# A change to a kernel

A Trainium2 kernel in raw Bass. Each change is traced through the code before it is run; then its result is given, and at the end why.

## The inputs

The reference program's inputs, by name, type and shape:

~~~text
r_dense_t: float32 [512, 256]
ids: int32 [512, 26]
tbl_0: float32 [1250, 64]
tbl_1: float32 [1000, 64]
tbl_2: float32 [12500, 64]
tbl_3: float32 [1000, 64]
tbl_4: float32 [1250, 64]
tbl_5: float32 [125000, 64]
tbl_6: float32 [1000, 64]
tbl_7: float32 [1000, 64]
tbl_8: float32 [1250, 64]
tbl_9: float32 [1250, 64]
tbl_10: float32 [125000, 64]
tbl_11: float32 [1250, 64]
tbl_12: float32 [1250, 64]
tbl_13: float32 [125000, 64]
tbl_14: float32 [12500, 64]
tbl_15: float32 [12500, 64]
tbl_16: float32 [1000, 64]
tbl_17: float32 [12500, 64]
tbl_18: float32 [1000, 64]
tbl_19: float32 [1000, 64]
tbl_20: float32 [12500, 64]
tbl_21: float32 [1000, 64]
tbl_22: float32 [12500, 64]
tbl_23: float32 [12500, 64]
tbl_24: float32 [1250, 64]
tbl_25: float32 [1250, 64]
W_top1: float32 [768, 512]
b_top1: float32 [512]
W_top2: float32 [512, 256]
b_top2: float32 [256]
W_top3: float32 [256, 1]
L0_rec_Wd: float32 [128, 256]
L0_rec_gd: float32 [128]
L0_rec_bd: float32 [128]
L0_rec_Ws: float32 [128, 64]
L0_rec_gs: float32 [128]
L0_rec_bs: float32 [128]
L0_rec_Wsi: float32 [32, 26]
L0_rec_gsi: float32 [32]
L0_rec_bsi: float32 [32]
L0_rec_Wl: float32 [512, 528]
L0_rec_gl: float32 [512]
L0_rec_bl: float32 [512]
~~~

## The kernel

This version passes the check below. Parts that the changes do not touch are left out, as marked.

~~~python
from contextlib import ExitStack
import numpy as np
import concourse.bass as bass
from concourse import mybir
ALU = mybir.AluOpType
ACT = mybir.ActivationFunctionType
AX = mybir.AxisListType
F32 = mybir.dt.float32
BF16 = mybir.dt.bfloat16
I32 = mybir.dt.int32
P = 128
EPS = 1e-5
B = 512
NT = 26
D = 64
E = 128
PR = 32
NI = PR + 1
DD = 256
MD = 512
USED = 384
H1, H2 = 512, 256
TILES = B // P
CH = NT * P // P
PAIRS = CH // 2
PERIOD = CH // 2
SPC = 6
SPB = 512 // PR
BANKS = P // SPB
J, G = 4, P // 4
IW = PR + 2
NZ = IW - 1
QA, QB = 4, 9
SUM_SLOT = divmod(1, QB)
DENSE_SUM_SLOT = divmod(NZ, QB)
CONST_SLOT = divmod(NZ + 1, QB)
GZ = 8
ZSTEPS = G // GZ
PARTS = 3
LAG_TURN, LAG_EMBED, LAG_PROJECT, LAG_SUM_BANK, LAG_NORM_BANK, LAG_Z, LAG_COPY_Z = 0, 1, 3, 4, 5, 6, 7
LAG_INTERACT, LAG_NORM_OUT, LAG_TURN_OUT = (8, 9), 9, 10
LAG_LAYER_1, LAG_LAYER_2 = (11, 12), 13
DENSE_AT = (2, 4, 5)
FOLD_AT = 5
FOLD_STEPS = -(-9 // 2)
DK, HK, ZK = DD // P, H1 // P, USED // P
CONSTS = {"ws": 2 * E, "gs": E, "wsi_t": PR, "wsi_rows": PERIOD * PR, "row_sample": PERIOD * SPC, "part_masks": 2 * PARTS, "bs": E, "eye": P, "gd": 1, "bd": 1,
          "gsi_p": 1, "gsi_q": QB, "bsi_col": P, "gl": ZK, "bl": ZK, "b1": HK, "b2": H2 // P, "w3": H2 // P}
VOCAB = [1250, 1000, 12500, 1000, 1250, 125000, 1000, 1000, 1250, 1250, 125000, 1250, 1250,
         125000, 12500, 12500, 1000, 12500, 1000, 1000, 12500, 1000, 12500, 12500, 1250, 1250]
def chunk_samples(c):
    return P * c // NT, (P * c + P - 1) // NT
def bank_pieces(k):
    half, kb = divmod(k, BANKS // 2)
    pieces = []
    for c in range(PERIOD):
        s0, s1 = chunk_samples(c)
        a, b = max(s0, SPB * kb), min(s1, SPB * kb + SPB - 1)
        if a <= b:
            pieces.append((half * PERIOD + c, a - s0, a - SPB * kb, b - a + 1))
    return pieces
def bank_after(u):
    return [k for k in range(BANKS) if bank_pieces(k)[-1][0] // 2 == u]
def z_after(u):
    return [k // 2 for k in bank_after(u) if k % 2]
def lagged(i, t, lag, own, before):
    if t >= lag:
        return [(i, t - lag)] if own else []
    return [(i - 1, t - lag + PAIRS)] if before else []
def behind(tile, n, depth):
    return not (isinstance(tile, int) and n < depth)
def build(nc, rows_at, tables, consts, dense, wl_slots, bsi_fold, w1, w2, y_out):
    with ExitStack() as ctx:
        def sb(name, shape, dt=F32):
            return ctx.enter_context(nc.sbuf_tensor(name, shape, dt))
        def psum(name, shape):
            return ctx.enter_context(nc.psum_tensor(name, shape, F32))
        def sem(name):
            return ctx.enter_context(nc.semaphore(name))
        consts_sb = sb("consts_sb", [P, sum(CONSTS.values())])
        def const(name, rows=P):
            names = list(CONSTS)
            at = sum(CONSTS[k] for k in names[:names.index(name)])
            return consts_sb[0:rows, at:at + CONSTS[name]]
# ... lines 85 to 93 left out
        b1_sb, b2_sb, w3_sb = const("b1"), const("b2"), const("w3")
        rows_sb = sb("rows_sb", [P, 2, TILES * CH], I32)
        row_index = sb("row_index", [P, (TILES + 1) * CH], I32)
        tile_index = sb("tile_index", [P, CH], I32)
        ws_mean = sb("ws_mean", [P, 2])
        ws_c = sb("ws_c", [P, 2, E])
# ... lines 100 to 105 left out
        sc_sb = sb("sc_sb", [PARTS * PARTS, PR])
        bs_parts = sb("bs_parts", [PARTS * PARTS, E], BF16)
        sc_parts = sb("sc_parts", [PARTS * PARTS, PR], BF16)
        split_hi = sb("split_hi", [PARTS * PARTS, 2, PARTS, E], BF16)
        split_f = sb("split_f", [PARTS * PARTS, 2, 4, E])
        gsi_pq = sb("gsi_pq", [P, QB])
        bsi_fold_sb = sb("bsi_fold_sb", [P, QB, P])
        sum_raw = sb("sum_raw", [PR, MD])
        ones_e = sb("ones_e", [P, PR])
        dense_sum = sb("dense_sum", [P, TILES, J, G])
        wl_sb = sb("wl_sb", [P, QB, MD])
        w1_sb = sb("w1_sb", [P, ZK + DK, H1])
        w2_sb = sb("w2_sb", [P, HK, H2])
        eps_sb = sb("eps_sb", [P, 1])
        warm_sb = sb("warm_sb", [P, 1])
        dense_wd = sb("dense_wd", [P, DK, B + E])
        dense_sb, wd_sb = dense_wd[:, :, 0:B], dense_wd[:, :, B:B + E]
        x_stats = sb("x_stats", [P, TILES, 6])
        x_mv = sb("x_mv", [P, TILES, 2])
        x_std = sb("x_std", [P, TILES])
        x_rstd = sb("x_rstd", [P, TILES])
        x_hat = sb("x_hat", [P, TILES, E])
        x_t = sb("x_t", [P, TILES, G, J])
        emb = sb("emb", [P, CH, D])
        emb_t = sb("emb_t", [P, PAIRS, P])
        sq_junk = sb("sq_junk", [P, 2, E])
        y_var = sb("y_var", [P, CH])
        y_std = sb("y_std", [P, CH])
        y_rstd = sb("y_rstd", [P, CH])
        y_norm = sb("y_norm", [P, CH, E])
        proj_sq = sb("proj_sq", [P, 2, SPB * PR])
        p_var = sb("p_var", [P, BANKS, SPB])
# ... lines 138 to 140 left out
        z_jp = sb("z_jp", [P, QA, G, QB])
        z_qp = sb("z_qp", [P, J, G, QB])
# ... lines 143 to 154 left out
        ps_z = psum("ps_z", [P, 512])
        ps_m = psum("ps_m", [P, 512])
        def y_bank(u):
            return ps_m[:, 0:2 * E].rearrange("p (r e) -> p r e", r=2) if u == PAIRS - 1 else ps_y[u % 2][:]
# ... lines 159 to 161 left out
        wl_loaded = sem("wl_loaded")
        top_loaded = sem("top_loaded")
        index_ready = sem("index_ready")
# ... lines 165 to 176 left out
        x_ready = sem("x_ready")
        gathered = [sem(f"gathered{c}") for c in range(CH)]
        pair_turned = sem("pair_turned")
        pair_copied = sem("pair_copied")
        pair_embedded = sem("pair_embedded")
# ... lines 182 to 187 left out
        p_var_ready = sem("p_var_ready")
        p_std_ready = sem("p_std_ready")
        p_rstd_ready = sem("p_rstd_ready")
        p_hat_ready = sem("p_hat_ready")
        dense_summed = sem("dense_summed")
        sums_folded = sem("sums_folded")
        const_folded = sem("const_folded")
        z_ready = sem("z_ready")
        z_copied = sem("z_copied")
        z_moved = sem("z_moved")
        sums_taken = sem("sums_taken")
        x_summed = sem("x_summed")
        z_regrouped = sem("z_regrouped")
        m_free = sem("m_free")
        o_ready = sem("o_ready")
        o_stats_ready = sem("o_stats_ready")
        o_mv_ready = sem("o_mv_ready")
        o_std_ready = sem("o_std_ready")
        o_rstd_ready = sem("o_rstd_ready")
        o_hat_ready = sem("o_hat_ready")
        o_turned = sem("o_turned")
        z_t_ready = sem("z_t_ready")
        h1_summed = sem("h1_summed")
        h1_ready = sem("h1_ready")
        h2_summed = sem("h2_summed")
        h2_ready = sem("h2_ready")
        y_summed = sem("y_summed")
        y_stored = sem("y_stored")
        DS_ROWS = slice(PR * DENSE_SUM_SLOT[0], PR * DENSE_SUM_SLOT[0] + PR)
        HALVES = ((0, 7), (7, PAIRS))
        block = ctx.enter_context(nc.Block())
        @block.sync
        def _(sp):
            sp.dma_start(rows_sb[:], rows_at).then_inc(rows_loaded, 16)
            sp.dma_start(consts_sb[:], consts).then_inc(consts_loaded, 16)
            sp.dma_start(dense_wd[:], dense).then_inc(x_loaded, 16)
            sp.wait_ge(pair_turned, 2)
            sp.dma_start(wl_sb[:], wl_slots).then_inc(wl_loaded, 16)
            sp.dma_start(bsi_fold_sb[:], bsi_fold).then_inc(wl_loaded, 16)
            sp.dma_start(w1_sb[:], w1).then_inc(top_loaded, 16)
            sp.dma_start(w2_sb[:], w2).then_inc(top_loaded, 16)
            sp.wait_ge(m_free, TILES + 2)
            sp.dma_start(y_out, y_sb[:].rearrange("p a b c -> p (a b c)")).then_inc(y_stored, 16)
            sp.wait_ge(y_stored, 16)
        @block.gpsimd
        def _(pool):
            halves = pool.alloc_register("halves")
            pool.reg_mov(halves, 1)
            def gather():
                for c in range(CH):
                    for half, (lo, hi) in enumerate(HALVES):
                        if c == 2 * lo:
                            pool.wait_ge(index_ready, halves)
                            pool.reg_add(halves, halves, 1)
                    pool.indirect_dma_start(
                        out=emb[:, c, :], out_offset=None, in_=tables,
                        in_offset=bass.IndirectOffsetOnAxis(
                            ap=tile_index[:, c:c + 1], axis=0),
                    ).then_inc(gathered[c], 16)
            with pool.Fori(0, TILES):
                gather()
        @block.scalar
        def _(act):
            def std_dense():
                act.wait_ge(x_stats_ready, TILES)
                nc.scalar.activation(x_std[:].rearrange("p (t a) -> p t a", a=1), x_mv[:, :, 1:2], ACT.Sqrt,
                                     bias=eps_sb[:, 0:1]).then_inc(x_std_ready, 1)
            def scale_dense():
                act.wait_ge(x_turned, 1)
                for t in range(TILES):
                    nc.scalar.activation(x_t[:, t].rearrange("p g j -> p j g"),
                                         ps_z[:, t * P:(t + 1) * P].rearrange("p (j g) -> p j g", j=J),
                                         ACT.Identity, bias=bd_sb[:, 0:1], scale=gd_sb[:, 0:1]
                                         ).then_inc(x_ready, 1)
            def copy_pair(i, t):
                n = PAIRS * i + t
                act.wait_ge(pair_turned, n + 1)
                if behind(i, t, 4):
                    act.wait_ge(pair_embedded, n - 3)
                nc.scalar.copy(emb_t[:, t, :], ps_t[t % 2][:]).then_inc(pair_copied, 1)
            def square_pair(i, t):
                n = PAIRS * i + t
                act.wait_ge(pair_embedded, n + 1)
                for r in range(2):
                    nc.scalar.activation(sq_junk[:, r, :], y_bank(t)[:, r, :], ACT.Square,
                                         scale=float(E) ** -0.5,
                                         accum_out=y_var[:, 2 * t + r:2 * t + r + 1]
                                         ).then_inc(y_squared, 1)
                act.wait_ge(y_squared, 2 * n + 2)
                if behind(i, t, 4):
                    act.wait_ge(y_rstd_ready, n - 3)
                nc.scalar.activation(y_std[:, 2 * t:2 * t + 2], y_var[:, 2 * t:2 * t + 2], ACT.Sqrt,
                                     bias=eps_sb[:, 0:1]).then_inc(y_std_ready, 1)
            def square_bank(i, k):
                m = BANKS * i + k
                act.wait_ge(bank_projected, m + 1)
                if behind(i, k, 2):
                    act.wait_ge(p_var_ready, m - 1)
                nc.scalar.activation(proj_sq[:, k % 2, :], ps_p[k % 2][:], ACT.Square,
                                     scale=float(PR) ** -0.5).then_inc(bank_squared, 1)
            def std_bank(i, k):
                m = BANKS * i + k
                act.wait_ge(p_var_ready, m + 1)
                if behind(i, k, 4):
                    act.wait_ge(p_rstd_ready, m - 3)
                nc.scalar.activation(p_std[:, k, :], p_var[:, k, :], ACT.Sqrt,
                                     bias=eps_sb[:, 0:1]).then_inc(p_std_ready, 1)
            def std_out(i):
                act.wait_ge(o_mv_ready, i + 1)
                nc.scalar.activation(o_std[:], o_mv[:, 1:2], ACT.Sqrt,
                                     bias=eps_sb[:, 0:1]).then_inc(o_std_ready, 1)
            def scale_z(i):
                act.wait_ge(o_turned, i + 1)
                for c in range(ZK):
                    nc.scalar.activation(z_t[:, c, :], ps_m[:, c * P:(c + 1) * P], ACT.Identity,
                                         bias=bl_sb[:, c:c + 1], scale=gl_sb[:, c:c + 1]
                                         ).then_inc(z_t_ready, 1)
            def relu_1(i):
                act.wait_ge(h1_summed, i + 1)
                for c in range(HK):
                    nc.scalar.activation(h1_t[:, c, :], ps_m[:, c * P:(c + 1) * P], ACT.Relu,
                                         bias=b1_sb[:, c:c + 1]).then_inc(h1_ready, 1)
            def relu_2(i):
                act.wait_ge(h2_summed, i + 1)
                for c in range(H2 // P):
                    nc.scalar.activation(h2_t[:, c, :], ps_m[:, c * P:(c + 1) * P], ACT.Relu,
                                         bias=b2_sb[:, c:c + 1]).then_inc(h2_ready, 1)
            def copy_y(i):
                act.wait_ge(y_summed, i + 1)
                nc.scalar.copy(y_sb[0:1, bass.ds(i, 1)].rearrange("p a g j -> p a j g"),
                               ps_m[0:1, 0:P].rearrange("p (a j g) -> p a j g", a=1, j=J)
                               ).then_inc(m_free, 1)
            def step(i, t, own, before):
                for tile, u in lagged(i, t, LAG_TURN, own, before):
                    copy_pair(tile, u)
                for tile, u in lagged(i, t, LAG_EMBED, own, before):
                    square_pair(tile, u)
                for tile, u in lagged(i, t, LAG_NORM_BANK, own, before):
                    for k in bank_after(u):
                        std_bank(tile, k)
                for tile, u in lagged(i, t, LAG_SUM_BANK, own, before):
                    for k in bank_after(u):
                        square_bank(tile, k)
                for lag, work in ((LAG_NORM_OUT, std_out), (LAG_TURN_OUT, scale_z), (LAG_LAYER_1[-1], relu_1),
                                  (LAG_LAYER_2, relu_2), (LAG_LAYER_2, copy_y)):
                    for tile, u in lagged(i, t, lag, own, before):
                        if u == PAIRS - 1:
                            work(tile)
            act.wait_ge(eps_ready, 1)
            nc.scalar.activation(warm_sb[:], eps_sb[:], ACT.Sqrt)
            for t in range(PAIRS):
                step(0, t, True, False)
                if t == DENSE_AT[0]:
                    std_dense()
                if t == DENSE_AT[1]:
                    scale_dense()
            with act.Fori(1, TILES) as i:
                for t in range(PAIRS):
                    step(i, t, True, True)
            for t in range(PAIRS):
                step(TILES, t, False, True)
        @block.vector
        def _(dve):
            chain = [0]
            def link(ins):
                chain[0] += 1
                ins.then_inc(dve_prep, 1)
                dve.wait_ge(dve_prep, chain[0])
# ... lines 356 to 358 left out
            link(nc.vector.tensor_tensor(row_index[:, 0:TILES * CH], rows_sb[:, 0, :], rows_sb[:, 1, :], ALU.add))
            nc.vector.tensor_copy(tile_index[:], row_index[:, 0:CH]).then_inc(index_ready, len(HALVES))
            nc.vector.memset(z_jp[:, QA - 1, :, NZ - (QA - 1) * QB:QB], 1.0)
            nc.vector.memset(items[:, :, 1], 1.0)
# ... lines 363 to 382 left out
            def place_wsi(k):
                lo = bank_pieces(k - 1)[-1][0] + 1 if k else 0
                hi = bank_pieces(k)[-1][0] + 1
                blocks = slice(SPC * lo, SPC * hi)
                nc.vector.tensor_tensor(
                    wsi_c[:, blocks, :].rearrange("p (c s) q -> p c s q", s=SPC),
                    wsi_rows[:, lo:hi, :].rearrange("p c (s q) -> p c s q", s=1).broadcast_to(
                        [P, hi - lo, SPC, PR]),
                    row_sample[:, blocks].rearrange("p (c s q) -> p c s q", s=SPC, q=1).broadcast_to(
                        [P, hi - lo, SPC, PR]), ALU.mult).then_inc(wsi_placed, 1)
            def split_bias():
                sides = ((bs_sb, bs_parts, E), (sc_sb, sc_parts, PR))
                rest, total = [bs_sb, sc_sb[:]], [None, None]
                for q in range(PARTS):
# ... lines 397 to 399 left out
                    for side, (_, dst, n) in enumerate(sides):
# ... lines 401 to 409 left out
                        else:
                            last = nc.vector.scalar_tensor_tensor(out=into, in0=hi, scalar=mask, in1=total[side],
                                                                  op0=ALU.mult, op1=ALU.add)
                        total[side] = into
                    link(last)
                nc.vector.tensor_copy(wsit_mean[:], wsit_mean[:]).then_inc(weights_ready, 1)
            def dense_stats():
                dve.wait_ge(x_projected, 1)
                for t in range(TILES):
                    nc.vector.bn_stats(x_stats[:, t, :], ps_m[:, t * E:(t + 1) * E]).then_inc(x_counted, 1)
                for t in range(TILES):
                    dve.wait_ge(x_counted, t + 1)
                    nc.vector.bn_aggr(x_mv[:, t, :], x_stats[:, t, :]).then_inc(x_stats_ready, 1)
            def dense_norm():
                dve.wait_ge(x_std_ready, 1)
                nc.vector.reciprocal(x_rstd[:], x_std[:]).then_inc(x_rstd_ready, 1)
                dve.wait_ge(x_rstd_ready, 1)
                for t in range(TILES):
                    nc.vector.tensor_scalar(x_hat[:, t, :], ps_m[:, t * E:(t + 1) * E], x_mv[:, t, 0:1],
                                            x_rstd[:, t:t + 1], ALU.subtract, ALU.mult).then_inc(x_hat_ready, 1)
            def sum_dense():
                dve.wait_ge(dense_summed, 1)
                nc.vector.tensor_copy(dense_sum[DS_ROWS].rearrange("p t j g -> p (t j g)"), ps_z[DS_ROWS]
                                      ).then_inc(x_summed, 1)
                dve.wait_ge(x_summed, 1)
            def take_sums():
                dve.wait_ge(wl_loaded, 32)
                link(nc.vector.tensor_scalar(gsi_pq[:], gsi_q_sb[:], gsi_p_sb[:, 0:1], None, ALU.mult))
                link(nc.vector.tensor_scalar(bsi_col_sb[:], bsi_col_sb[:], float(E) / 2, None, ALU.mult))
                dve.wait_ge(sums_folded, 1)
                link(nc.vector.tensor_copy(sum_raw[:], ps_m[0:PR, :]))
                scale_wl((SUM_SLOT[1], DENSE_SUM_SLOT[1], CONST_SLOT[1]))
                (qa, qb) = SUM_SLOT
                nc.vector.tensor_scalar(wl_sb[PR * qa:PR * qa + PR, qb, :], sum_raw[:], gsi_p_sb[0:PR, 0:1],
                                        None, ALU.mult)
                nc.vector.tensor_copy(wl_sb[DS_ROWS, DENSE_SUM_SLOT[1], :], ps_m[DS_ROWS]
                                      ).then_inc(sums_taken, 1)
            def scale_wl(slots):
                for qb in slots:
                    last = nc.vector.tensor_scalar(wl_sb[:, qb, :], wl_sb[:, qb, :], gsi_pq[:, qb:qb + 1], None,
                                                   ALU.mult)
                link(last)
            def take_const():
                dve.wait_ge(const_folded, 1)
                nc.vector.tensor_copy(wl_sb[DS_ROWS, CONST_SLOT[1], :], ps_m[DS_ROWS]).then_inc(m_free, 1)
            def norm_pair(i, t):
                n = PAIRS * i + t
# ... lines 457 to 470 left out
            def sum_bank(i, k):
                m = BANKS * i + k
                dve.wait_ge(bank_squared, m + 1)
                if behind(i, k, 4):
                    dve.wait_ge(p_std_ready, m - 3)
                nc.vector.tensor_reduce(p_var[:, k, :],
                                        proj_sq[:, k % 2, :].rearrange("p (s q) -> p s q", q=PR),
                                        AX.X, ALU.add).then_inc(p_var_ready, 1)
            def norm_bank(i, k):
# ... lines 480 to 482 left out
                s = k // 2
                if s >= ZSTEPS // 2:
                    dve.wait_ge(z_ready, ZSTEPS * i + 1)
                elif behind(i, s, ZSTEPS):
                    dve.wait_ge(z_ready, ZSTEPS * (i - 1) + s + 1)
                if k % 2 == 0:
                    nc.vector.tensor_copy(
                        items[:, k * SPB:(k + 2) * SPB, 0],
                        x_t[:, bass.ds(i, 1), s * GZ:(s + 1) * GZ].rearrange("p a g j -> p (a g j)"))
                dve.wait_ge(p_rstd_ready, m + 1)
                nc.vector.tensor_tensor(
                    items[:, k * SPB:(k + 1) * SPB, 2:IW], ps_p[k % 2][:].rearrange("p (s q) -> p s q", q=PR),
                    p_rstd[:, k, :].rearrange("p (s q) -> p s q", q=1).broadcast_to([P, SPB, PR]),
                    ALU.mult).then_inc(p_hat_ready, 1)
            def copy_z(i, s):
                dve.wait_ge(z_ready, ZSTEPS * i + s + 1)
                if s == 0 and behind(i, s, ZSTEPS):
                    dve.wait_ge(z_regrouped, 2 * i)
                z = ps_z[:, 0:GZ * NZ].rearrange("p (g q) -> p g q", q=NZ)
                full = (QA - 1) * QB
                nc.vector.tensor_copy(z_jp[:, 0:QA - 1, s * GZ:(s + 1) * GZ, :],
                                      z[:, :, 0:full].rearrange("p g (a b) -> p a g b", b=QB))
                nc.vector.tensor_copy(z_jp[:, QA - 1, s * GZ:(s + 1) * GZ, 0:NZ - full],
                                      z[:, :, full:NZ]).then_inc(z_copied, 1)
            def regroup_z(i, half):
                groups = slice(half * G // 2, (half + 1) * G // 2)
                dve.wait_ge(z_copied, ZSTEPS * i + ZSTEPS // 2 * (half + 1))
                for j in range(J):
                    for qa in range(QA):
                        nc.vector.tensor_copy(z_qp[PR * qa:PR * qa + PR, j, groups, :],
                                              z_jp[PR * j:PR * j + PR, qa, groups, :]
                                              ).then_inc(z_moved, 1)
                dve.wait_ge(z_moved, J * QA * (2 * i + half + 1))
                nc.vector.tensor_copy(z_qp[DS_ROWS, :, groups, DENSE_SUM_SLOT[1]],
                                      dense_sum[DS_ROWS, bass.ds(i, 1), :, groups].rearrange("p a j g -> p (a j) g")
                                      ).then_inc(z_regrouped, 1)
            def norm_out(i):
                dve.wait_ge(o_ready, i + 1)
                nc.vector.bn_stats(o_stats[:], ps_m[:]).then_inc(o_stats_ready, 1)
                counted = i + 1 if isinstance(i, int) else dve.snap(i + 1)
                dve.wait_ge(o_stats_ready, 1)
                dve.wait_ge(o_stats_ready, counted)
                nc.vector.bn_aggr(o_mv[:], o_stats[:]).then_inc(o_mv_ready, 1)
                dve.wait_ge(o_std_ready, i + 1)
                nc.vector.reciprocal(o_rstd[:], o_std[:]).then_inc(o_rstd_ready, 1)
                dve.wait_ge(o_rstd_ready, i + 1)
                nc.vector.tensor_scalar(o_hat[:], ps_m[:, 0:USED], o_mv[:, 0:1], o_rstd[:, 0:1],
                                        ALU.subtract, ALU.mult).then_inc(o_hat_ready, 1)
            def renew_index(i, half):
                lo, hi = HALVES[half]
                dve.wait_ge(pair_turned, PAIRS * i + hi)
                nc.vector.tensor_copy(tile_index[:, 2 * lo:2 * hi],
                                      row_index[:, bass.ds((i + 1) * CH + 2 * lo, 2 * (hi - lo))]
                                      ).then_inc(index_ready, 1)
            def step(i, t, own, before):
                for tile, u in lagged(i, t, LAG_EMBED, own, before):
                    for half, (lo, hi) in enumerate(HALVES):
                        if u == hi - 1:
                            renew_index(tile, half)
                    norm_pair(tile, u)
                for tile, u in lagged(i, t, LAG_NORM_BANK, own, before):
                    for k in bank_after(u):
                        norm_bank(tile, k)
                for tile, u in lagged(i, t, LAG_SUM_BANK, own, before):
                    for k in bank_after(u):
                        sum_bank(tile, k)
                for tile, u in lagged(i, t, LAG_COPY_Z, own, before):
                    for s in z_after(u):
                        copy_z(tile, s)
                        if s % 2:
                            regroup_z(tile, s // 2)
                for tile, u in lagged(i, t, LAG_NORM_OUT, own, before):
                    if u == PAIRS - 1:
                        norm_out(tile)
            for t in range(PAIRS):
                if t == LAG_NORM_BANK + 1:
                    dve.wait_ge(x_ready, TILES)
                step(0, t, True, False)
                if t == LAG_EMBED:
                    split_bias()
# ... lines 563 to 572 left out
                if t == FOLD_AT + FOLD_STEPS + 1:
                    plain = [qb for qb in range(QB)
                             if qb not in (SUM_SLOT[1], DENSE_SUM_SLOT[1], CONST_SLOT[1])]
                    scale_wl(plain)
# ... lines 577 to 580 left out
            for t in range(PAIRS):
                step(TILES, t, False, True)
        @block.tensor
        def _(pe):
            pe.wait_ge(weights_ready, 1)
            nc.tensor.matmul(ps_m[0:PARTS * PARTS, 0:PR], ones_sb[:], wsit_c[:],
                             start=True, stop=True).then_inc(sc_summed, 1)
            def project_dense():
                pe.wait_ge(x_loaded, 16)
                pe.wait_ge(m_free, 1)
                for t in range(TILES):
                    for c in range(DK):
                        mm = nc.tensor.matmul(ps_m[:, t * E:(t + 1) * E], dense_sb[:, c, t * P:(t + 1) * P],
                                              wd_sb[:, c, :], start=(c == 0), stop=(c == DK - 1))
                mm.then_inc(x_projected, 1)
            def turn_dense():
                pe.wait_ge(x_hat_ready, TILES)
                for t in range(TILES):
                    mm = nc.tensor.transpose(ps_z[:, t * P:(t + 1) * P], x_hat[:, t, :], eye_sb[:])
                mm.then_inc(x_turned, 1)
            def sum_dense():
                pe.wait_ge(x_ready, TILES)
                nc.tensor.matmul(ps_z[DS_ROWS], ones_e[:], x_t[:].rearrange("p t g j -> p t j g"),
                                 start=True, stop=True).then_inc(dense_summed, 1)
            def turn_pair(i, t):
                n = PAIRS * i + t
                for c in (2 * t, 2 * t + 1):
                    pe.wait_ge(gathered[c], 16 * (i + 1))
                if behind(i, t, 2):
                    pe.wait_ge(pair_copied, n if t == 0 else n - 1)
                nc.tensor.transpose(ps_t[t % 2][:], emb[:, 2 * t:2 * t + 2, :].rearrange("p a b -> p (a b)"),
                                    eye_sb[:]).then_inc(pair_turned, 1)
            def embed_pair(i, t):
                n = PAIRS * i + t
                pe.wait_ge(pair_copied, n + 1)
                if t == PAIRS - 1:
                    pe.wait_ge(m_free, i + 2)
                elif behind(i, t, 2):
                    pe.wait_ge(y_normed, 2 * (n - 2 if t < 2 else n - 1))
                nc.tensor.matmul(y_bank(t), emb_t[:, t, :], ws_c[:], start=True, stop=True
                                 ).then_inc(pair_embedded, 1)
            def project_bank(i, k):
                m = BANKS * i + k
                pieces = bank_pieces(k)
                pe.wait_ge(y_normed, CH * i + pieces[-1][0] + 1)
                if isinstance(i, int) and i == 0 and k < BANKS // 2:
                    pe.wait_ge(wsi_placed, k + 1)
                if behind(i, k, 2):
                    pe.wait_ge(p_hat_ready, m - 1)
                out = ps_p[k % 2][:].rearrange("p (s q) -> p s q", q=PR)
                nc.tensor.matmul(out, bs_parts[:], sc_parts[:].rearrange("p (s q) -> p s q", s=1).broadcast_to(
                    [PARTS * PARTS, SPB, PR]), start=True, stop=True, skip_group_check=True)
                for c, b0, o0, nb in pieces:
                    mm = nc.tensor.matmul(out[:, o0:o0 + nb, :], y_norm[:, c, :],
                                          wsi_c[:, SPC * (c % PERIOD) + b0:SPC * (c % PERIOD) + b0 + nb, :],
                                          start=False, stop=True, skip_group_check=True)
                mm.then_inc(bank_projected, 1)
            def z_step(i, s):
                pe.wait_ge(p_hat_ready, BANKS * i + 2 * s + 2)
                if behind(i, s, 1):
                    pe.wait_ge(z_copied, ZSTEPS * i + s)
                for g in range(GZ):
                    for j in range(J):
                        b = J * (s * GZ + g) + j
                        mm = nc.tensor.matmul(ps_z[PR * j:PR * j + PR, g * NZ:(g + 1) * NZ],
                                              items[:, b, 2:IW], items[:, b, 0:NZ], start=True, stop=True)
                mm.then_inc(z_ready, 1)
            def fold_sums(qb):
                if qb == 0:
                    pe.wait_ge(wl_loaded, 32)
                mm = nc.tensor.matmul(ps_m[:], bsi_fold_sb[:, qb, :], wl_sb[:, qb, :],
                                      start=(qb == 0), stop=(qb == QB - 1))
                if qb == QB - 1:
                    mm.then_inc(sums_folded, 1)
            def fold_const():
                pe.wait_ge(sums_taken, 1)
                nc.tensor.matmul(ps_m[:], bsi_col_sb[:], sum_raw[:], start=True, stop=True
                                 ).then_inc(const_folded, 1)
            def interact(i, part):
                if part == 0:
                    pe.wait_ge(z_regrouped, 2 * (i + 1))
                n = -(-QB // len(LAG_INTERACT))
                for q in range(n * part, min(n * part + n, QB)):
                    mm = nc.tensor.matmul(ps_m[:], z_qp[:, :, :, q].rearrange("p j g -> p (j g)"),
                                          wl_sb[:, q, :], start=(q == 0), stop=(q == QB - 1))
                if q == QB - 1:
                    mm.then_inc(o_ready, 1)
            def turn_out(i):
                pe.wait_ge(o_hat_ready, i + 1)
                for c in range(ZK):
                    mm = nc.tensor.transpose(ps_m[:, c * P:(c + 1) * P], o_hat[:, c * P:(c + 1) * P], eye_sb[:])
                mm.then_inc(o_turned, 1)
            def layer_1(i, part):
                if part == 0:
                    pe.wait_ge(z_t_ready, ZK * (i + 1))
                n = HK // len(LAG_LAYER_1)
                for m in range(n * part, n * part + n):
                    for c in range(ZK + DK):
                        rhs = z_t[:, c, :] if c < ZK else dense_sb[:, c - ZK, bass.ds(i * P, P)]
                        mm = nc.tensor.matmul(ps_m[:, m * P:(m + 1) * P], w1_sb[:, c, m * P:(m + 1) * P], rhs,
                                              start=(c == 0), stop=(c == ZK + DK - 1))
                if m == HK - 1:
                    mm.then_inc(h1_summed, 1)
            def layer_2(i):
                pe.wait_ge(h1_ready, HK * (i + 1))
                for m in range(H2 // P):
                    for c in range(HK):
                        mm = nc.tensor.matmul(ps_m[:, m * P:(m + 1) * P], w2_sb[:, c, m * P:(m + 1) * P],
                                              h1_t[:, c, :], start=(c == 0), stop=(c == HK - 1))
                mm.then_inc(h2_summed, 1)
            def layer_3(i):
                pe.wait_ge(h2_ready, H2 // P * (i + 1))
                for c in range(H2 // P):
                    mm = nc.tensor.matmul(ps_m[0:1, 0:P], w3_sb[:, c:c + 1], h2_t[:, c, :],
                                          start=(c == 0), stop=(c == H2 // P - 1))
                mm.then_inc(y_summed, 1)
            def step(i, t, own, before):
                for tile, u in lagged(i, t, LAG_TURN, own, before):
                    turn_pair(tile, u)
                for tile, u in lagged(i, t, LAG_EMBED, own, before):
                    embed_pair(tile, u)
                for tile, u in lagged(i, t, LAG_LAYER_2, own, before):
                    if u == PAIRS - 1:
                        layer_2(tile)
                for tile, u in lagged(i, t, LAG_Z, own, before):
                    for s in z_after(u):
                        z_step(tile, s)
                for tile, u in lagged(i, t, LAG_PROJECT, own, before):
                    for k in bank_after(u):
                        project_bank(tile, k)
                for part, lag in enumerate(LAG_INTERACT):
                    for tile, u in lagged(i, t, lag, own, before):
                        if u == PAIRS - 1:
                            interact(tile, part)
                for tile, u in lagged(i, t, LAG_TURN_OUT, own, before):
                    if u == PAIRS - 1:
                        turn_out(tile)
                for part, lag in enumerate(LAG_LAYER_1):
                    for tile, u in lagged(i, t, lag, own, before):
                        if u == PAIRS - 1:
                            layer_1(tile, part)
                for tile, u in lagged(i, t, LAG_LAYER_2, own, before):
                    if u == PAIRS - 1:
                        layer_3(tile)
            for t in range(PAIRS):
                if t == LAG_PROJECT + 1:
                    pe.wait_ge(weights_ready, 2)
                if t == LAG_Z + 3:
                    pe.wait_ge(x_summed, 1)
                step(0, t, True, False)
                if t == DENSE_AT[0] - 1:
                    project_dense()
                if t == DENSE_AT[1]:
                    turn_dense()
                if t == DENSE_AT[2]:
                    sum_dense()
                if t >= FOLD_AT:
                    for qb in range(2 * (t - FOLD_AT), min(QB, 2 * (t - FOLD_AT + 1))):
                        fold_sums(qb)
                if t == FOLD_AT + FOLD_STEPS + 1:
                    fold_const()
            pe.wait_ge(top_loaded, 32)
            with pe.Fori(1, TILES) as i:
                for t in range(PAIRS):
                    step(i, t, True, True)
            for t in range(PAIRS):
                step(TILES, t, False, True)
def kernel(**inputs):
    import concourse.bacc as bacc
    from concourse.bass_utils import run_bass_kernel_spmd
    a = {k: np.asarray(v) for k, v in inputs.items()}
    arrays = {}
    base = np.concatenate([[0], np.cumsum(VOCAB)[:-1]]).astype(np.int32)
    rows = np.stack([a["ids"].reshape(-1), np.tile(base, B)])
    arrays["rows_at"] = np.ascontiguousarray(rows.reshape(2, TILES * CH, P).transpose(2, 0, 1))
    arrays["tables"] = np.concatenate([a[f"tbl_{t}"] for t in range(NT)], axis=0)
    consts = {}
    dense = a["r_dense_t"].T.reshape(DK, P, TILES, G, J).transpose(1, 0, 2, 4, 3)
    def k_major(w, k):
        return np.ascontiguousarray(w.reshape(k, P, -1).transpose(1, 0, 2))
    dense = np.concatenate([dense.reshape(P, DK, B), k_major(a["L0_rec_Wd"].T, DK)], axis=2)
    consts["gd"], consts["bd"] = a["L0_rec_gd"], a["L0_rec_bd"]
    consts["ws"] = np.zeros((2, D, 2, E), np.float32)
    for r in range(2):
        consts["ws"][r, :, r] = a["L0_rec_Ws"].T
    consts["gs"] = np.tile(a["L0_rec_gs"], (P, 1))
    consts["bs"] = np.tile(a["L0_rec_bs"], (PARTS * PARTS, 1))
# ... lines 768 to 784 left out
    for n, (hi, lo) in enumerate(zip(*np.tril_indices(NI, k=-1))):
# ... lines 786 to 794 left out
    consts["gsi_p"] = np.ascontiguousarray(np.tile(gsi, QA).reshape(P, 1))
# ... lines 796 to 805 left out
    w1 = a["W_top1"]
# ... lines 807 to 826 left out
    args = [nc.dram_tensor(f"in_{k}", v.shape, mybir.dt.from_np(v.dtype), kind="ExternalInput").ap()
            for k, v in arrays.items()]
    y_out = nc.dram_tensor("y_out", (1, B), F32, kind="ExternalOutput").ap()
# ... lines 830 to 833 left out
~~~

## The check

Each version is built for the chip and then run in the instruction-level simulator with its race detector on. The run must end, and the outputs must be finite and agree with the reference within bounds. A version can fail by a data race, a semaphore race, a deadlock, NaN or inf, wrong values, a read of memory that it has not written, or a refusal by the build. The simulator fills memory that was never written with NaN and refuses most reads of bytes that still belong to an earlier tile.

## Change 1, to the kernel above

~~~diff
--- before.py
+++ after.py
@@ -112,7 +112,7 @@
         bsi_fold_sb = sb("bsi_fold_sb", [P, QB, P])
         sum_raw = sb("sum_raw", [PR, MD])
         ones_e = sb("ones_e", [P, PR])
-        dense_sum = sb("dense_sum", [P, TILES, J, G])
+        dense_sum = sb("dense_sum", [P, TILES, G])
         wl_sb = sb("wl_sb", [P, QB, MD])
         w1_sb = sb("w1_sb", [P, ZK + DK, H1])
         w2_sb = sb("w2_sb", [P, HK, H2])
@@ -194,7 +194,6 @@
         const_folded = sem("const_folded")
         z_ready = sem("z_ready")
         z_copied = sem("z_copied")
-        z_moved = sem("z_moved")
         sums_taken = sem("sums_taken")
         x_summed = sem("x_summed")
         z_regrouped = sem("z_regrouped")
@@ -214,6 +213,8 @@
         y_summed = sem("y_summed")
         y_stored = sem("y_stored")
         DS_ROWS = slice(PR * DENSE_SUM_SLOT[0], PR * DENSE_SUM_SLOT[0] + PR)
+        REGROUPED = 2 * J * QA
+        WL_PIECE = 3
         HALVES = ((0, 7), (7, PAIRS))
         block = ctx.enter_context(nc.Block())
         @block.sync
@@ -221,10 +222,15 @@
             sp.dma_start(rows_sb[:], rows_at).then_inc(rows_loaded, 16)
             sp.dma_start(consts_sb[:], consts).then_inc(consts_loaded, 16)
             sp.dma_start(dense_wd[:], dense).then_inc(x_loaded, 16)
-            sp.wait_ge(pair_turned, 2)
-            sp.dma_start(wl_sb[:], wl_slots).then_inc(wl_loaded, 16)
+            for q in range(0, QB, WL_PIECE):
+                sp.wait_ge(pair_turned, 1 + q // WL_PIECE)
+                sp.dma_start(wl_sb[:, q:q + WL_PIECE, :], wl_slots[:, q:q + WL_PIECE, :]).then_inc(wl_loaded, 16)
+            sp.wait_ge(pair_turned, 1 + QB // WL_PIECE)
             sp.dma_start(bsi_fold_sb[:], bsi_fold).then_inc(wl_loaded, 16)
-            sp.dma_start(w1_sb[:], w1).then_inc(top_loaded, 16)
+            for n in range(2):
+                half = slice(n * (ZK + DK) // 2, (n + 1) * (ZK + DK) // 2)
+                sp.wait_ge(pair_turned, 2 + n + QB // WL_PIECE)
+                sp.dma_start(w1_sb[:, half, :], w1[:, half, :]).then_inc(top_loaded, 16)
             sp.dma_start(w2_sb[:], w2).then_inc(top_loaded, 16)
             sp.wait_ge(m_free, TILES + 2)
             sp.dma_start(y_out, y_sb[:].rearrange("p a b c -> p (a b c)")).then_inc(y_stored, 16)
@@ -233,19 +239,43 @@
         def _(pool):
             halves = pool.alloc_register("halves")
             pool.reg_mov(halves, 1)
-            def gather():
-                for c in range(CH):
-                    for half, (lo, hi) in enumerate(HALVES):
-                        if c == 2 * lo:
-                            pool.wait_ge(index_ready, halves)
-                            pool.reg_add(halves, halves, 1)
+            def gather(half):
+                lo, hi = HALVES[half]
+                pool.wait_ge(index_ready, halves)
+                pool.reg_add(halves, halves, 1)
+                for c in range(2 * lo, 2 * hi):
                     pool.indirect_dma_start(
                         out=emb[:, c, :], out_offset=None, in_=tables,
                         in_offset=bass.IndirectOffsetOnAxis(
                             ap=tile_index[:, c:c + 1], axis=0),
                     ).then_inc(gathered[c], 16)
-            with pool.Fori(0, TILES):
-                gather()
+            copies = pool.alloc_register("copies")
+            pool.reg_mov(copies, ZSTEPS // 2)
+            outs = pool.alloc_register("outs")
+            pool.reg_mov(outs, 1)
+            def regroup_z(first, half):
+                groups = slice(half * G // 2, (half + 1) * G // 2)
+                pool.wait_ge(z_copied, copies)
+                pool.reg_add(copies, copies, ZSTEPS // 2)
+                if half == 0 and not first:
+                    pool.wait_ge(o_ready, outs)
+                    pool.reg_add(outs, outs, 1)
+                for j in range(J):
+                    for qa in range(QA):
+                        nc.gpsimd.tensor_copy(z_qp[PR * qa:PR * qa + PR, j, groups, :],
+                                              z_jp[PR * j:PR * j + PR, qa, groups, :]
+                                              ).then_inc(z_regrouped, 1)
+            for half in range(2):
+                gather(half)
+            for half in range(2):
+                gather(half)
+                regroup_z(True, half)
+            with pool.Fori(2, TILES):
+                for half in range(2):
+                    gather(half)
+                    regroup_z(False, half)
+            for half in range(2):
+                regroup_z(False, half)
         @block.scalar
         def _(act):
             def std_dense():
@@ -429,11 +459,11 @@
                                             x_rstd[:, t:t + 1], ALU.subtract, ALU.mult).then_inc(x_hat_ready, 1)
             def sum_dense():
                 dve.wait_ge(dense_summed, 1)
-                nc.vector.tensor_copy(dense_sum[DS_ROWS].rearrange("p t j g -> p (t j g)"), ps_z[DS_ROWS]
+                nc.vector.tensor_copy(dense_sum[:].rearrange("p t g -> p (t g)"), ps_z[:, 0:B // J]
                                       ).then_inc(x_summed, 1)
                 dve.wait_ge(x_summed, 1)
             def take_sums():
-                dve.wait_ge(wl_loaded, 32)
+                dve.wait_ge(wl_loaded, 16 * (QB // WL_PIECE + 1))
                 link(nc.vector.tensor_scalar(gsi_pq[:], gsi_q_sb[:], gsi_p_sb[:, 0:1], None, ALU.mult))
                 link(nc.vector.tensor_scalar(bsi_col_sb[:], bsi_col_sb[:], float(E) / 2, None, ALU.mult))
                 dve.wait_ge(sums_folded, 1)
@@ -497,25 +527,15 @@
             def copy_z(i, s):
                 dve.wait_ge(z_ready, ZSTEPS * i + s + 1)
                 if s == 0 and behind(i, s, ZSTEPS):
-                    dve.wait_ge(z_regrouped, 2 * i)
+                    dve.wait_ge(z_regrouped, REGROUPED * i)
                 z = ps_z[:, 0:GZ * NZ].rearrange("p (g q) -> p g q", q=NZ)
                 full = (QA - 1) * QB
+                nc.vector.tensor_copy(z_jp[:, DENSE_SUM_SLOT[0], s * GZ:(s + 1) * GZ, DENSE_SUM_SLOT[1]],
+                                      dense_sum[:, bass.ds(i, 1), s * GZ:(s + 1) * GZ].rearrange("p a g -> p (a g)"))
                 nc.vector.tensor_copy(z_jp[:, 0:QA - 1, s * GZ:(s + 1) * GZ, :],
                                       z[:, :, 0:full].rearrange("p g (a b) -> p a g b", b=QB))
                 nc.vector.tensor_copy(z_jp[:, QA - 1, s * GZ:(s + 1) * GZ, 0:NZ - full],
                                       z[:, :, full:NZ]).then_inc(z_copied, 1)
-            def regroup_z(i, half):
-                groups = slice(half * G // 2, (half + 1) * G // 2)
-                dve.wait_ge(z_copied, ZSTEPS * i + ZSTEPS // 2 * (half + 1))
-                for j in range(J):
-                    for qa in range(QA):
-                        nc.vector.tensor_copy(z_qp[PR * qa:PR * qa + PR, j, groups, :],
-                                              z_jp[PR * j:PR * j + PR, qa, groups, :]
-                                              ).then_inc(z_moved, 1)
-                dve.wait_ge(z_moved, J * QA * (2 * i + half + 1))
-                nc.vector.tensor_copy(z_qp[DS_ROWS, :, groups, DENSE_SUM_SLOT[1]],
-                                      dense_sum[DS_ROWS, bass.ds(i, 1), :, groups].rearrange("p a j g -> p (a j) g")
-                                      ).then_inc(z_regrouped, 1)
             def norm_out(i):
                 dve.wait_ge(o_ready, i + 1)
                 nc.vector.bn_stats(o_stats[:], ps_m[:]).then_inc(o_stats_ready, 1)
@@ -549,8 +569,6 @@
                 for tile, u in lagged(i, t, LAG_COPY_Z, own, before):
                     for s in z_after(u):
                         copy_z(tile, s)
-                        if s % 2:
-                            regroup_z(tile, s // 2)
                 for tile, u in lagged(i, t, LAG_NORM_OUT, own, before):
                     if u == PAIRS - 1:
                         norm_out(tile)
@@ -600,8 +618,10 @@
                 mm.then_inc(x_turned, 1)
             def sum_dense():
                 pe.wait_ge(x_ready, TILES)
-                nc.tensor.matmul(ps_z[DS_ROWS], ones_e[:], x_t[:].rearrange("p t g j -> p t j g"),
-                                 start=True, stop=True).then_inc(dense_summed, 1)
+                for j in range(J):
+                    mm = nc.tensor.matmul(ps_z[PR * j:PR * j + PR, 0:B // J].rearrange("p (t g) -> p t g", g=G),
+                                          ones_e[:], x_t[:, :, :, j], start=True, stop=True)
+                mm.then_inc(dense_summed, 1)
             def turn_pair(i, t):
                 n = PAIRS * i + t
                 for c in (2 * t, 2 * t + 1):
@@ -647,7 +667,7 @@
                 mm.then_inc(z_ready, 1)
             def fold_sums(qb):
                 if qb == 0:
-                    pe.wait_ge(wl_loaded, 32)
+                    pe.wait_ge(wl_loaded, 16 * (QB // WL_PIECE + 1))
                 mm = nc.tensor.matmul(ps_m[:], bsi_fold_sb[:, qb, :], wl_sb[:, qb, :],
                                       start=(qb == 0), stop=(qb == QB - 1))
                 if qb == QB - 1:
@@ -658,7 +678,7 @@
                                  ).then_inc(const_folded, 1)
             def interact(i, part):
                 if part == 0:
-                    pe.wait_ge(z_regrouped, 2 * (i + 1))
+                    pe.wait_ge(z_regrouped, REGROUPED * (i + 1))
                 n = -(-QB // len(LAG_INTERACT))
                 for q in range(n * part, min(n * part + n, QB)):
                     mm = nc.tensor.matmul(ps_m[:], z_qp[:, :, :, q].rearrange("p j g -> p (j g)"),
@@ -739,7 +759,7 @@
                         fold_sums(qb)
                 if t == FOLD_AT + FOLD_STEPS + 1:
                     fold_const()
-            pe.wait_ge(top_loaded, 32)
+            pe.wait_ge(top_loaded, 48)
             with pe.Fori(1, TILES) as i:
                 for t in range(PAIRS):
                     step(i, t, True, True)
~~~

### Trace

1. Hunks in order.
   - `dense_sum` shrinks to [P, 4, 32].
   - Semaphore `z_moved` goes.
   - `REGROUPED` = 2·4·4 = 32 and `WL_PIECE` = 3 appear.
   - SP loads `wl_sb` in pieces and `w1_sb` in two, paced by `pair_turned`.
   - Pool's `gather` works per half; Pool gains registers `copies` and `outs` and takes over `regroup_z` (`z_jp` to `z_qp`).
   - DVE `sum_dense` copies `ps_z[:, 0:128]`; `take_sums` waits on a new total.
   - `copy_z` waits on `REGROUPED * i` and writes the dense sum into `z_jp`; DVE's `regroup_z` and its call go.
   - PE `sum_dense` becomes four matmuls; `fold_sums`, `interact` and `top_loaded` get new counts.

2. SP loads. Pieces q = 0, 3, 6 wait for `pair_turned` 1, 2, 3; `bsi_fold` waits for 4; the w1 halves wait for 5 and 6. The w1 slices are 0:2 and 2:5, since ZK + DK = 5, so every slot is loaded. `wl_loaded` reaches 4·16 = 64, and both waits ask 16·(3+1) = 64. `top_loaded` reaches 48, which is the wait. The Trainium skill's DMA page warns that an intermediate value of a shared semaphore does not say which DMA landed; here only full totals are awaited. Can PE block on 64 before SP may issue? `fold_sums(0)` comes after step t = 5, when six transposes have been issued, and only four are needed. There is no cycle.

3. Dense sum, PE side. For each j, `ones_e` ([128, 32]) against `x_t[:, :, :, j]` ([128, 4, 32]) gives 32 rows by 128 columns at `ps_z[32j:32j+32, 0:128]`. Start partitions 0, 32, 64, 96 are the same output positions that `z_step` uses. Each `start=True` clears its own quadrant only, and nothing accumulates across matmuls. The four fill all 128 partitions before the increment on the last. The skill's TensorE page has matmuls complete in program order, so `dense_summed` covers all four. The earlier transposes in `ps_z` were read by ACT before `x_ready` reached 4, which PE awaits. DVE's copy is 128 columns into 4·32, so the shapes agree. The later `z_step(0, 0)` falls at t = 3+6 = 9, where PE awaits `x_summed`.

4. Does the value reach the same place? `DENSE_SUM_SLOT` = divmod(33, 9) = (3, 6). `dense_sum[32j+p, t, g]` is the sum for sample (t, g, j). `copy_z` puts it in `z_jp[32j+p, 3, g, 6]`, and the regroup for qa = 3 moves it to `z_qp[96+p, j, g, 6]`. The old code wrote the same sum into that address. The z copy into qa = 3 stops at NZ−27 = 6, exclusive, so it does not overwrite slot 6. Each s covers its own eight groups, so s = 0..3 fill 32.

5. Initialisation of `z_jp` slots 6 to 8: a memset writes 1.0 there, then `copy_z` overwrites slot 6. Could the two DVE writes be unordered? Between them lie later linked DVE instructions whose completion is awaited, for example in `split_bias`, and the queue is strict FIFO. That write order holds. Slots 7 and 8 stay 1.0, slot 7 for the constant.

6. `z_copied` is attached to the third copy only, while Pool now reads what all three wrote. Does the third's completion cover the first two? The skill's PSUM page calls the VectorE queue strict FIFO, and its VectorE page has the next op start only when the pipe has drained, apart from instructions that are not held. Completion of the last therefore follows the earlier writes; the items copy in `norm_bank`, signalled only by the following `p_hat_ready`, relies on the same order towards PE.

7. Pool counts. ZSTEPS = 4, so `copies` runs 2, 4 (tile 0), 6, 8 (tile 1), 10, 12 and 14, 16. Regroups occur for tile 0 in the straight code, tiles 1 and 2 in `Fori(2, TILES)`, and tile 3 after it. `outs` is 1, 2, 3 for tiles 1, 2, 3, meaning `interact` of tile i−1 has finished reading `z_qp`. Half 1 follows that wait in Pool program order. Gathers: tiles 0 and 1 straight, 2 and 3 in the loop; `halves` runs 1 to 8. `index_ready` starts at 2 and each renewal adds one, so the thresholds match. The sequencer reads registers directly in the wait, just as `halves` is used.

8. Reuse of `z_jp`: `copy_z(i, 0)` waits for 32·i, which is every Pool copy of tile i−1, and later s follow. The `s == 0` calls fall at t = 3+7 = 10 as own work, so i is 0 (nothing to wait for) or the loop register (wait taken). `interact` waits for 32·(i+1). Only Pool increments `z_regrouped`, and every target is the full sum up to its tile, so no partial set can satisfy a wait early. The maximum is 128.

9. Deadlock, the main question: Pool now holds gathers behind regroups. `z_after` gives s = 0, 1, 2, 3 at u = 3, 6, 9, 12; `copy_z` runs at t = 10, then t = 0, 3, 6 of the next tile.
   - Tile 1: `gather(0)` needs `index_ready` 3, from DVE at t = 7 of tile 0. `regroup_z(0, half 0)` needs `copy_z(0, 1)` at tile 1 t = 0. Its `z_step` ran on PE at t = 12 of tile 0, so it does not need tile 1's second half.
   - Next, `gather(1)` needs the renewal at tile 1 t = 0, earlier in that same DVE step. PE needs those rows only at turn 7.
   - Regroup half 1 needs `copy_z(0, 3)` at t = 6, from `z_step(0, 3)` at PE t = 5, still before turn 7. PE's `interact(0, 0)` comes at t = 7, after `turn_pair(1, 7)`, whose gather has been issued earlier.
   - Middle, i = 2: regroup of tile 1 waits `o_ready` 1, made at tile 1 t = 8, and `copy_z(1, 1)` at tile 2 t = 0. Both precede turn 7 of tile 2.
   - Last: after the loop, tile 3 waits `o_ready` 3, made at tile 3 t = 8, and z copies in the drain; no gather remains.
   The graph runs forward throughout.

10. Pool's operands. `z_qp` and `z_jp` are both SBUF, so the ban on GpSimd in PSUM is not touched. Both start on 32-partition boundaries with 32 partitions; free shapes are 16·9 each. Input and output partitions differ (32j to 32qa). The skill says a core works on its own 16 partitions for ordinary compute but does not say that a copy may not shift; that remains the least certain legality point. Its warning about consecutive Pool instructions concerns reading what another core just wrote; none of these copies reads `z_qp`. WAW across tiles goes through PE's complete `z_regrouped` wait and back through `o_ready`. Sharing a port with DVE costs time only.

11. Left out: parts of `norm_bank`, `norm_pair`, `split_bias` and `kernel`; the printed changed lines do not turn on them. The removed `z_moved` has no printed use left.

12. Weighing: no fault followed from the counts, bytes or orders. The riskiest access is Pool writing `z_qp` while PE may read it; `pool.wait_ge(o_ready, outs)` closes it, and `copy_z`'s `REGROUPED * i` wait closes the reverse side on `z_jp`. A small doubt remains about the shifting GpSimd copy. The expected result is a pass.

Verdict before the run: it passes the check (chance of passing: 86 in 100).

### Result

The version failed with a data race.

~~~text
RaceCondition: Serialization hazard (Pool instruction with Q7 core 2 reading SBUF partitions 32-47 then Pool instruction with Q7 core 0 reading SBUF partitions 32-47): the earlier instruction completes at semaphore $131 >= 32 and engine Pool has only waited for $131 >= 16 when the current instruction issues; two Q7 cores both reading, or both writing, the same 16 SBUF partitions at the same time can corrupt data and hang the Pool engine (seen on trn2 hardware). Make the Pool engine wait for the earlier instruction's completion before it issues the current one.
Earlier instruction:
I-198 :  PL DMACopy out=[dt.float32@emb_set+768:[[1664, 128], [1, 64]]] in=[dt.float32@in_tables_set:[[64, 480500], [1, 64]], dt.int32@tile_index_set+12:[[26, 128], [1, 1]], R[Pool_last_index_196]] queue=qPoolDynamic mode=Copy oob_is_err=True cce_op=AluOpType.bypass single_packet=False ant_dge_precooked=False  update:S[gathered12]+=16
Current instruction:
I-208 :  PL TensorCopy out=[dt.float32@z_qp_set+288:[[1152, 32], [1, 144]]] in=[dt.float32@z_jp_set+36864:[[1152, 32], [1, 144]]]  update:S[z_regrouped]++1
~~~

## Trying a fix

The message pairs tile 1's gather of column 12, complete at gathered12 >= 32, with a regroup copy reading `z_jp` from partition 32 (j = 1, qa = 0). In the full-height gather, partitions 32-47 belong to core 2; in the copy, whose cores count from its start partition, to core 0. Pool has only 16 through the renewal chain: `gather(half)` is followed directly by `regroup_z(True, half)`, and the `z_copied` count awaited there says nothing of tile 1's gather of column 12. Moving `regroup_z` onto Pool set this off. The loop has the same slip, and so has each gather issued after unfinished copies. A repair can use completion waits both ways: each column's `gathered` before copying, `z_regrouped` before the next gather. `pair_turned` will not do for half 1, since `interact` stops PE before those turns.

~~~diff
--- before.py
+++ after.py
@@ -252,4 +252,14 @@
             copies = pool.alloc_register("copies")
             pool.reg_mov(copies, ZSTEPS // 2)
+            landed = pool.alloc_register("landed")
+            pool.reg_mov(landed, 32)
+            moved = pool.alloc_register("moved")
+            pool.reg_mov(moved, J * QA)
+            def land(half):
+                lo, hi = HALVES[half]
+                for c in range(2 * lo, 2 * hi):
+                    pool.wait_ge(gathered[c], landed)
+                if half == 1:
+                    pool.reg_add(landed, landed, 16)
             outs = pool.alloc_register("outs")
             pool.reg_mov(outs, 1)
@@ -266,12 +276,16 @@
                                               z_jp[PR * j:PR * j + PR, qa, groups, :]
                                               ).then_inc(z_regrouped, 1)
+                pool.wait_ge(z_regrouped, moved)
+                pool.reg_add(moved, moved, J * QA)
             for half in range(2):
                 gather(half)
             for half in range(2):
                 gather(half)
+                land(half)
                 regroup_z(True, half)
             with pool.Fori(2, TILES):
                 for half in range(2):
                     gather(half)
+                    land(half)
                     regroup_z(False, half)
             for half in range(2):
~~~

`landed` is 32, 48, 64 for tiles 1 to 3, and `moved` runs 16 to 128, so every switch between gathers and copies has a completion wait. Tile 0's second-half gathers are covered because DVE waits for `pair_turned` 13 before the second `z_copied`. Gathers and copies finish without PE, so no cycle arises. The copies always use cores 0 and 1 on matching blocks. A fault hidden elsewhere in the change, or a limit on registers, is the remaining risk and looks small. Chance of passing: 85 in 100.

The patched version passed the check.

The run bears out the missing completion waits. It does not show that the missing `z_regrouped` wait before a gather would have failed the check by itself, since both waits went in together, and the patched version was not run on a chip. The fault is cured, and the copies stay on Pool. The overlap of Pool's copies with gathers in flight is given up. The `z_regrouped` wait of the last three regroups guards no gather; placing it before `gather` would avoid that. On "before those turns": pair 7's turn precedes `interact`; pairs 8 to 12 are blocked.

## Why change 1 failed

The rule comes from the message: two Q7 cores may not both read, or both write, the same 16 partitions at once, or data can be corrupted and Pool can hang. It says that this was seen on trn2 hardware, so a chip is at risk; this program was not run on one. Before the change Pool issued only gathers, whose index reads all start at partition 0, while DVE did the regroup copies.

The trace in hindsight. Step 10 went wrong. It said the warning "concerns reading what another core just wrote; none of these copies reads `z_qp`", and so tested only stale data among the copies. It doubted whether a copy may shift partitions, but never listed which core reads which partitions, nor set a copy beside the gather before it. Step 9 saw that Pool mixes gathers and regroups, and asked only about deadlock. Step 12 named Pool writing `z_qp` against PE as the riskiest access, and so carried the gap of step 10 into the verdict.

The printed code showed the pairing: sources at `PR * j` against a 128-partition index read, with no Pool wait for the gather's completion between the two. The reverse order, a regroup and then the next gather, had no wait on `z_regrouped` either; the patched version closes both, and no run tested them apart. The copies among themselves keep one core per partition, since all starts are multiples of 32 and each spans 32. The counts in steps 2, 7 and 8 and the order in step 9 hold on recount.

To carry over. When compute moves to Pool next to indirect DMAs or other Pool work, list for each operand which core reads or writes which 16 partitions, counted from its start partition, and require a completion wait wherever an instruction and any earlier one not yet known to be complete, even with others between them, give the same partitions to different cores and both read them or both write them.
